# A change to a kernel

A Trainium2 kernel in raw Bass. Each change is traced through the code before it is run; then its result is given, and at the end why.

## The inputs

From the reference program:

~~~python
kernel_name = 'mk_gnn_preln_d1_gnn_r64_c17fb7'
_drawn_inputs = setup_inputs
def setup_inputs(seed: int=0):
    np.random.seed(seed)
    _w = jnp.asarray
    def _rec_inputs():
        import jax
        import jax.numpy as jnp
        _gk = jax.random.key(seed)
        x = -0.0003929 + 0.9999 * jax.random.normal(jax.random.fold_in(_gk, 1), (256, 1024), jnp.float32)
        _s = jax.random.randint(jax.random.fold_in(_gk, 2), (4096,), 0, 256, jnp.int32)
        _d = jax.random.randint(jax.random.fold_in(_gk, 3), (4096,), 0, 256, jnp.int32)
        _loop = jnp.arange(256, dtype=jnp.int32)
        src = jnp.concatenate([_s, _d, _loop])
        dst = jnp.concatenate([_d, _s, _loop])
        _o = jnp.argsort(dst, stable=True)
        src = src[_o]
        dst = dst[_o]
        return (x, src, dst)
    x, src, dst = _rec_inputs()
    def _L0_gnn_setup():
        import jax, jax.numpy as jnp
        import numpy as np
        NH, NO = (64, 192)
        N = NH + NO
        E_HH, E_OO, E_HO = (128, 640, 256)
        E = E_HH + E_OO + E_HO
        D = 1024
        key = jax.random.key(seed)
        ks = jax.random.split(key, 12)
        w = lambda k, s: jax.random.normal(k, s, jnp.float32) * 0.02
        return {'n_f': jax.random.normal(ks[0], (N, D), jnp.float32), 'W_hh': w(ks[1], (2 * D, D)), 'b_hh': jnp.zeros((D,), jnp.float32), 'W_oo': w(ks[2], (2 * D, D)), 'b_oo': jnp.zeros((D,), jnp.float32), 'W_ho': w(ks[3], (2 * D, D)), 'b_ho': jnp.zeros((D,), jnp.float32), 'W_a': w(ks[4], (D, 1)), 'b_a': jnp.zeros((1,), jnp.float32), 'W_hn': w(ks[5], (2 * D, D)), 'b_hn': jnp.zeros((D,), jnp.float32), 'W_on': w(ks[6], (2 * D, D)), 'b_on': jnp.zeros((D,), jnp.float32), 'edge_src': jax.random.randint(ks[7], (E,), 0, N, jnp.int32), 'edge_dst': jax.random.randint(ks[8], (E,), 0, N, jnp.int32)}
    _L0_gnn_all = _L0_gnn_setup()
    _L0_gnn_in = {k: v for k, v in _L0_gnn_all.items() if k in ('W_hh', 'b_hh', 'W_oo', 'b_oo', 'W_ho', 'b_ho', 'W_a', 'b_a', 'W_hn', 'b_hn', 'W_on', 'b_on')}
    del _L0_gnn_all
    return {'x': x, 'src': src, 'dst': dst, 'L0_gnn_W_hh': _L0_gnn_in['W_hh'], 'L0_gnn_b_hh': _L0_gnn_in['b_hh'], 'L0_gnn_W_oo': _L0_gnn_in['W_oo'], 'L0_gnn_b_oo': _L0_gnn_in['b_oo'], 'L0_gnn_W_ho': _L0_gnn_in['W_ho'], 'L0_gnn_b_ho': _L0_gnn_in['b_ho'], 'L0_gnn_W_a': _L0_gnn_in['W_a'], 'L0_gnn_b_a': _L0_gnn_in['b_a'], 'L0_gnn_W_hn': _L0_gnn_in['W_hn'], 'L0_gnn_b_hn': _L0_gnn_in['b_hn'], 'L0_gnn_W_on': _L0_gnn_in['W_on'], 'L0_gnn_b_on': _L0_gnn_in['b_on']}
def setup_inputs(seed=0):
    import zlib
    import numpy as np
    out = dict(_drawn_inputs(seed))
    spreads = {'L0_gnn_b_hh': (0.0, 2.0),
     'L0_gnn_b_oo': (0.0, 2.0),
     'L0_gnn_b_ho': (0.0, 0.8),
     'L0_gnn_b_hn': (0.0, 0.1),
     'L0_gnn_b_on': (0.0, 0.1)}
    factors = {'L0_gnn_W_hh': 21.779, 'L0_gnn_W_oo': 8.0, 'L0_gnn_W_ho': 8.0, 'L0_gnn_W_a': 8.0}
    for name, (base, spread) in spreads.items():
        noise = np.random.default_rng([zlib.crc32(name.encode()), seed]).standard_normal(out[name].shape)
        drawn = base * np.exp(spread * noise) if base else spread * noise
        out[name] = jnp.asarray(drawn.astype(out[name].dtype))
    for name, factor in factors.items():
        out[name] = (out[name] * factor).astype(out[name].dtype)
    return out
~~~

## The kernel

This version passes the check below. Parts that the changes do not touch are left out, as marked.

~~~python
from contextlib import ExitStack
import concourse.bass as bass
from concourse import mybir
ALU = mybir.AluOpType
ACT = mybir.ActivationFunctionType
AX = mybir.AxisListType
F32 = mybir.dt.float32
F32R = mybir.dt.float32r
I32 = mybir.dt.int32
BF16 = mybir.dt.bfloat16
P = 128
BANK = 512
EPS = 1e-5
ABSENT = -3.0e38
MAGIC = 12582912.0
RING = 4
SORTED_RING = 8
WIN = 64
GROUP = 15
RAW = 8
SPLIT = 3
def gnn_kernel(nc, x, src, dst, w_edge, b_edge, w_a, b_a, w_node, b_node, out, e_types, n_first):
    N, D = x.shape
    E = src.shape[0]
    NT = N // P
    KC = D // P
    ET = E // P
    HALVES = D // BANK
    first_tile = [sum(e_types[:i]) // P for i in range(len(e_types))]
    tiles_of = [e // P for e in e_types]
    NTYPE = len(e_types)
    NW = N // WIN
    NB = NW * NW
    CT = tiles_of[2]
    ST = CT + NB - 1
# ... lines 36 to 39 left out
    with ctx:
        def sb(name, shape, dt=F32):
            return ctx.enter_context(nc.sbuf_tensor(name, shape, dt))
        def sem(name):
            return ctx.enter_context(nc.semaphore(name))
# ... lines 45 to 47 left out
        w_raw = sb("w_raw", [P, RAW, D])
# ... lines 49 to 56 left out
        iota_row = sb("iota_row", [P, N])
        iota_win = sb("iota_win", [P, 2, WIN])
        numbers = sb("numbers", [P, SORTED_RING, 2])
        iota_half = sb("iota_half", [P, P], BF16)
        before = sb("before", [P, P], BF16)
        ones = sb("ones", [P, P], BF16)
        scratch = sb("scratch", [P, 2, 2304])
# ... lines 64 to 67 left out
        BC = NB * CT
        member = flat[:, 0:BC // 2].bitcast(BF16)
        earlier = flat[:, BC // 2:BC // 2 + BC]
        totals = flat[:, BC // 2 + BC:BC // 2 + 2 * BC]
        running = flat[:, BC // 2 + 2 * BC:BC // 2 + 3 * BC]
        upto_b = flat[:, 4352:4352 + NB * NB].rearrange("p (b c) -> p b c", b=NB)
        place = flat[:, BC // 2 + 3 * BC:BC // 2 + 4 * BC]
        spread = [flat[:, 2304 * i:2304 * i + GROUP * P // 2].bitcast(BF16).rearrange("p (t q) -> p t q", q=P)
                  for i in range(2)]
        lots = [flat[:, 2304 * i + GROUP * P // 2:2304 * i + GROUP * (P + 2 * ST) // 2].bitcast(BF16)
                .rearrange("p (t a s) -> p t a s", a=2, s=ST) for i in range(2)]
        ends = sb("ends", [P, 2, 2, CT])
        ends_tmp = place[:, 0:6 * CT].rearrange("p (i a t) -> p i a t", i=3, a=2)
        bucket = sb("bucket", [P, 5, CT])
        bucket_tmp = earlier[:, 0:3 * CT].rearrange("p (i t) -> p i t", i=3)
        by_bucket = sb("by_bucket", [P, 10, NB])
# ... lines 84 to 111 left out
        ZERO, DST, SRC = 0, 1, 3
# ... lines 113 to 116 left out
        psum = ctx.enter_context(nc.psum_tensor("psum", [P, 8, BANK], F32))
# ... lines 118 to 120 left out
        def psum2(b):
            return psum[:, b:b + 2, :].rearrange("p a n -> p (a n)")
        def z_tile(b, t):
            nodes = psum[:, b % 2, :].rearrange("p (k t n) -> p k t n", k=2, t=NT)[:, :, t, :]
            return nodes if t else nodes.rearrange("p k (q n) -> p k q n", q=2)
# ... lines 126 to 134 left out
        dve_step = sem("dve_step")
        act_step = sem("act_step")
        pool_step = sem("pool_step")
# ... lines 138 to 149 left out
        hi_ready = sem("hi_ready")
        lo_ready = sem("lo_ready")
        lo_pool = sem("lo_pool")
# ... lines 153 to 160 left out
        gather_done = sem("gather_done")
        logit_ready = sem("logit_ready")
        shi_ready = sem("shi_ready")
        scaled_ready = sem("scaled_ready")
        scatter_done = sem("scatter_done")
        member_ready = sem("member_ready")
        ranks_done = sem("ranks_done")
        ranks_copied = sem("ranks_copied")
        running_ready = sem("running_ready")
        place_ready = sem("place_ready")
        lots_ready = sem("lots_ready")
        spread_ready = sem("spread_ready")
        spread_used = sem("spread_used")
        bucketed_ready = sem("bucketed_ready")
        route_ready = sem("route_ready")
        edgeT_done = sem("edgeT_done")
        edgeT_hi_ready = sem("edgeT_hi_ready")
        edgeT_ready = sem("edgeT_ready")
        biased_z = sem("biased_z")
# ... lines 180 to 208 left out
        OO, HH, HO, HN_H, ON_H, ON_Z, HN_Z = 0, 2, 4, 6, 7, 8, 9
# ... lines 210 to 212 left out
        LATE = len(late_hi)
        def row(v):
            return v.rearrange("(a d) -> a d", a=1).broadcast_to([P, v.shape[0]])
        def bc(a, shape, axis):
            v = a.rearrange("p (u n) -> p u n", u=1) if axis == 2 else a.rearrange("p (n u) -> p n u", u=1)
            return v.broadcast_to(shape)
        def wide(q):
            return hot[:, q, :, :]
        def slot_of(n):
            if n < ON_H * KC:
                return w_hi[:, n % SPLIT, :], w_lo[:, n % SPLIT, :]
            return late_hi[(n - ON_H * KC) % LATE], late_lo[(n - ON_H * KC) % LATE]
        def wait_slot(eng, n):
            if n < ON_H * KC + SPLIT:
                eng.wait_ge(chunk_used, n + 1 - SPLIT)
            elif n < ON_H * KC + LATE:
                eng.wait_ge(gather_done, all_tiles - 1)
            else:
                eng.wait_ge(chunk_used, n + 1 - LATE)
        def by_pool(n):
            s = n // KC
            return s in (ON_H, ON_Z) or (s in (HH, HH + 1, HN_H) and n % 2 == 1)
        def low_taken(n):
            if by_pool(n):
                return lo_pool, sum(by_pool(m) for m in range(n + 1))
            return lo_ready, sum(not by_pool(m) for m in range(n + 1))
        def tiles(eng, first, count, step):
            n = SORTED_RING
            rounds = count // n
            with eng.Fori(0, rounds) as r:
                for j in range(n):
                    step(r * n + (first + j), (first + j) % n)
            for t in range(first + rounds * n, first + count):
                step(t, t % n)
        block = ctx.enter_context(nc.Block())
        @block.sync
        def _(sp):
# ... lines 250 to 253 left out
            def half_matrix(w, half, s):
                for c in range(KC):
                    if s * KC + c >= RAW:
                        sp.wait_ge(*low_taken(s * KC + c - RAW))
                    sp.dma_start(w_raw[:, c % RAW, :], w[bass.ds(half * D + c * P, P), :]).then_inc(w_in[c % RAW], 16)
            for s, (w, half) in enumerate(halves):
                half_matrix(w, half, s)
            for t in range(NT):
                n = len(halves) * KC + t
                sp.wait_ge(*low_taken(n - RAW))
                sp.dma_start(w_raw[:, n % RAW, :], x[t * P:(t + 1) * P, :]).then_inc(w_in[n % RAW], 16)
            sp.wait_ge(out_ready, 1)
            sp.dma_start(out[n_first:P, :], out_sb[n_first:P, 0, :]).then_inc(out_saved, 16)
# ... lines 267 to 272 left out
        def _(pool):
            step = [0]
            def own(ins):
                step[0] += 1
                ins.then_inc(pool_step, 1)
                pool.wait_ge(pool_step, step[0])
            ts, tt = nc.gpsimd.tensor_scalar, nc.gpsimd.tensor_tensor
            own(nc.gpsimd.memset(ident[:, :], 0.0))
            nc.gpsimd.affine_select(out=ident[:, :], in_=ident[:, :], compare_op=ALU.not_equal, fill=1.0, base=0,
                                    pattern=[[-1, P]], channel_multiplier=1).then_inc(consts, 1)
            own(nc.gpsimd.iota(iota_i, pattern=[[1, N]], base=0, channel_multiplier=0))
            nc.gpsimd.tensor_copy(iota_row[:, :], iota_i).then_inc(consts, 1)
            pool.wait_ge(consts, 2)
            nc.gpsimd.tensor_copy(iota_half[:, :], iota_row[:, 0:P])
            nc.gpsimd.tensor_copy(ident_r[:, :], ident[:, :]).then_inc(consts, 1)
# ... lines 288 to 291 left out
            nc.gpsimd.affine_select(out=upto_b, in_=upto_b, compare_op=ALU.is_ge, fill=0.0, base=0,
                                    pattern=[[1, NB], [-1, NB]], channel_multiplier=0).then_inc(consts, 1)
            nc.gpsimd.affine_select(out=before[:, :], in_=before[:, :], compare_op=ALU.is_gt, fill=0.0, base=0,
                                    pattern=[[1, P]], channel_multiplier=-1).then_inc(consts, 1)
# ... lines 296 to 301 left out
            def whole(out_, tmp, in_, scale, shift):
                own(ts(tmp[0], in_, scale, shift, ALU.mult, ALU.add))
                own(ts(tmp[1], tmp[0], MAGIC, None, ALU.add))
                own(ts(out_, tmp[1], -MAGIC, None, ALU.add))
            def summed(out_, a):
                n = a.shape[1]
                while n > 2:
                    n //= 2
                    own(tt(a[:, 0:n, :], a[:, 0:n, :], a[:, n:2 * n, :], ALU.add))
                own(tt(out_, a[:, 0, :], a[:, 1, :], ALU.add))
            pool.wait_ge(ids_ready, 1)
            mine = ids[:, :, first_sorted:ET]
            window, number = ends[:, 0, :, :], ends[:, 1, :, :]
# ... lines 315 to 318 left out
            own(tt(bucket[:, 1, :], bucket[:, 0, :], window[:, 0, :], ALU.add))
            S3 = [P, NB, CT]
            def by_b(a):
                return a.rearrange("p (b t) -> p b t", b=NB)
            for b in range(NB):
                ins = ts(by_b(member)[:, b, :], bucket[:, 1, :], float(b), None, ALU.is_equal)
            ins.then_inc(member_ready, 1)
            pool.wait_ge(ranks_copied, 2)
            pool.wait_ge(running_ready, 1)
            own(tt(running, running, totals, ALU.subtract))
            run, tot = by_b(running), by_b(totals)
            end, count, tb_, upto, first_t, base = (by_bucket[:, i, :] for i in (0, 1, 4, 5, 6, 8))
            own(tt(end, run[:, :, CT - 1], tot[:, :, CT - 1], ALU.add))
            own(tt(count, end, run[:, :, 0], ALU.subtract))
            whole(tb_, (by_bucket[:, 2, :], by_bucket[:, 3, :]), count, 1.0 / P, 0.5 - 0.5 / P)
            S2 = [P, NB, NB]
            own(tt(upto_b, upto_b, bc(tb_, S2, 2), ALU.mult))
            summed(upto, upto_b.rearrange("p b c -> p c b"))
            own(tt(first_t, upto, tb_, ALU.subtract))
            own(ts(by_bucket[:, 7, :], first_t, float(P), None, ALU.mult))
            own(tt(base, by_bucket[:, 7, :], run[:, :, 0], ALU.subtract))
            own(tt(place, earlier, running, ALU.add))
            own(tt(by_b(place), by_b(place), bc(base, S3, 1), ALU.add))
            own(tt(place, place, member, ALU.mult))
            pos, sorted_tile, slot = bucket[:, 2, :], bucket[:, 3, :], bucket[:, 4, :]
            summed(pos, by_b(place))
            whole(sorted_tile, (bucket_tmp[:, 0, :], bucket_tmp[:, 1, :]), pos, 1.0 / P, 0.5 / P - 0.5)
            own(ts(bucket_tmp[:, 2, :], sorted_tile, -float(P), None, ALU.mult))
            own(tt(slot, bucket_tmp[:, 2, :], pos, ALU.add))
            pool.sem_inc(place_ready, 1)
            rf = [route_f[:, i, :] for i in range(7)]
            for b in range(NB):
                ins = ts(route_b[:, b, :], iota_row[0:1, 0:ST], upto[0:1, b:b + 1], None, ALU.is_ge)
            own(ins)
            summed(rf[0], route_b)
            own(ts(rf[1], rf[0], float(NB - 1), None, ALU.min))
            whole(rf[4], (rf[2], rf[3]), rf[1], 1.0 / NW, 0.5 / NW - 0.5)
            own(ts(rf[5], rf[4], -float(NW), None, ALU.mult))
            own(tt(rf[6], rf[5], rf[1], ALU.add))
            ts(rf[0], rf[6], float(D), None, ALU.mult)
            ts(rf[2], rf[4], float(D), float(NW * D), ALU.mult, ALU.add)
            own(ts(rf[3], rf[1], float(WIN), float(4 * BANK), ALU.mult, ALU.add))
            for i, offset in enumerate((rf[0], rf[2], rf[3])):
                ins = nc.gpsimd.tensor_copy(route[:, :, i], offset)
            ins.then_inc(route_ready, 1)
            def low_parts_by_pool(s):
                for n in filter(by_pool, range(s * KC, (s + 1) * KC)):
                    pool.wait_ge(hi_ready, n + 1)
                    tt(slot_of(n)[1], w_raw[:, n % RAW, :], slot_of(n)[0].bitcast(F32), ALU.subtract).then_inc(lo_pool, 1)
            for s in (HH, HH + 1):
                low_parts_by_pool(s)
            pool.wait_ge(chunk_used, (HH + 2) * KC)
            for part, q in ((nfT_hi, slice(0, 4, 3)), (nfT_lo, slice(1, 3))):
                ins = nc.gpsimd.tensor_copy(packed[:, :, q, :],
                                            part[:, 0:KC, 0:P].rearrange("p k (q n) -> p k q n", q=2).bitcast(F32))
            ins.then_inc(packed_ready, 1)
            pool.wait_ge(bucketed_ready, 1)
            pool.wait_ge(scatter_done, first_sorted)
            def carried():
                pool.sem_inc(pool_waited, 1)
            def sorted_hots(r, n):
                if not (isinstance(r, int) and r == 0):
                    pool.wait_ge(shot_ready, r * SORTED_RING)
                    carried()
                nc.gpsimd.tensor_copy(numbers[:, 0:n, :], bucketed[:, :, bass.ds(r * SORTED_RING, n)]
                                      .rearrange("p a t -> p t a")).then_inc(numbers_ready, 1)
                pool.wait_ge(numbers_ready, r + 1)
                carried()
                for j in range(n):
                    if j % 2 == 0 and not (isinstance(r, int) and r == 0):
                        pool.wait_ge(scatter_done, r * SORTED_RING + (first_sorted + min(j + 2, n) - SORTED_RING))
                        carried()
                    for a, part in enumerate((DST, SRC)):
# ... lines 392 to 403 left out
            for i, (rows, t, sums) in enumerate(second_type_rows):
                n = len(halves) * KC + t
                pool.wait_ge(w_in[n % RAW], 16 * (n // RAW + 1))
                pool.wait_ge(relu_done, i + 1)
                if i:
                    pool.wait_ge(out_ready, i)
                tt(out_sb[rows, t, :], sums[rows, :], w_raw[rows, n % RAW, :], ALU.add).then_inc(out_ready, 1)
        @block.scalar
        def _(act):
# ... lines 413 to 424 left out
            def split4(dst_, done, ready, first_bank):
                for k in range(4):
                    act.wait_ge(done, k + 1)
                    nc.scalar.copy(dst_[:, k, :], psum[:, first_bank + k, :]).then_inc(ready, 1)
            def high_parts(s, between={}, first=0, upto=KC):
                for c in range(first, upto):
                    n = s * KC + c
                    act.wait_ge(w_in[n % RAW], 16 * (n // RAW + 1))
                    if n >= SPLIT:
                        wait_slot(act, n)
                    nc.scalar.copy(slot_of(n)[0], w_raw[:, n % RAW, :]).then_inc(hi_ready, 1)
                    if c in between:
                        between[c]()
            def ranks_out():
                act.wait_ge(ranks_done, 1)
                for a, b in ((earlier, 4), (totals, 6)):
                    nc.scalar.copy(a.rearrange("p (i n) -> p i n", i=2), psum[:, b:b + 2, 0:BC // 2]).then_inc(ranks_copied, 1)
            def table_hi(i, end, t):
                if end:
                    act.wait_ge(chunk_used, (OO + 2) * KC)
                else:
                    act.wait_ge(tb_biased, t + 1)
                from_ = psum2(4 + 2 * t) if end else biased[:, t, :]
                nc.scalar.copy(table[:, end, t, 0, :], from_).then_inc(tb_hi, 1)
            def win_table_hi(i, end, t, j):
                if end:
                    act.wait_ge(chunk_used, (HO + 2) * KC)
                else:
                    act.wait_ge(tb_biased, NT + t + 1)
                act.wait_ge(gather_done, first_sorted - 1)
                rows = slice(j * WIN, (j + 1) * WIN)
                from_ = psum2(4 + 2 * t) if end else biased[:, t, :]
                nc.scalar.copy(win_table[rows, end, 2 * t + j, :], from_[rows, :]).then_inc(tb_hi, 1)
            def load_bias(b):
                act.dma_start(bias[:, 0, :], row(b)).then_inc(bias_in, 16)
            def pairs_out(m, upto):
                act.wait_ge(scatter_done, upto)
                for c in range(NT):
                    nc.scalar.copy(pairs[:, c, m, :, :].rearrange("p a n -> p (a n)"), p_pair[c]).then_inc(pairs_ready, 1)
            def transposed(t, b, parts=4, bank=None):
                act.wait_ge(tr_done, t + 1)
                if not isinstance(t, int) or t > 2:
                    act.wait_ge(gather_done, t - 2)
                elif t == 2:
                    act.wait_ge(edgeT_done, 4)
                nc.scalar.copy(hotT[:, b, 0:parts, :].rearrange("p c e -> p (c e)"),
                               (bank or p_tr[b])[:, 0:parts * P]).then_inc(hotT_ready, 1)
# ... lines 472 to 499 left out
            def scaled(t, q):
                act.wait_ge(logit_ready, t + 1)
                nc.scalar.activation(logit_hot[:, q, :], sorted_hot[:, q, DST, :].bitcast(F32), ACT.Copy,
                                     scale=logit[:, q:q + 1]).then_inc(scaled_ready, 1)
            def sorted_step(t, q):
                transposed(t + 1, (q + 1) % 2, 2)
                scaled(t - 1, (q - 1) % SORTED_RING)
# ... lines 507 to 536 left out
            def fold_out(s, bank, rows):
                own_rows = slice(WIN - rows.start, P - rows.start)
                act.wait_ge(chunk_used, (s + 1) * KC)
                nc.scalar.copy(fold[own_rows, :], psum2(bank)[rows, :]).then_inc(folded, 1)
# ... lines 541 to 546 left out
        def _(dve):
            step = [0]
            def own(ins):
                step[0] += 1
                ins.then_inc(dve_step, 1)
                dve.wait_ge(dve_step, step[0])
# ... lines 553 to 563 left out
            dve.wait_ge(sq_ready, NT)
            nc.vector.tensor_scalar(stats[:, 3, :], stats[:, 2, :], 1.0 / D, EPS, ALU.mult, ALU.add).then_inc(var_ready, 1)
            dve.wait_ge(std_ready, 1)
            own(nc.vector.reciprocal(stats[:, 5, :], stats[:, 4, :]))
# ... lines 568 to 570 left out
            own(nc.vector.tensor_tensor(stats[:, 8, :], stats[:, 5, :], stats[:, 6, :], ALU.mult))
            nc.vector.tensor_tensor(stats[:, 9, :], stats[:, 8, :], stats[:, 1, :], ALU.mult).then_inc(norm_ready, 1)
            def split4(dst_lo, dst_hi, hi, ready, first_bank):
                for k in range(4):
                    dve.wait_ge(hi, k + 1)
                    nc.vector.tensor_tensor(dst_lo[:, k, :], psum[:, first_bank + k, :], dst_hi[:, k, :].bitcast(F32),
                                            ALU.subtract).then_inc(ready, 1)
            def low_parts(s, between={}, first=0, upto=KC):
                for c in range(first, upto):
                    n = s * KC + c
                    if not by_pool(n):
                        dve.wait_ge(hi_ready, n + 1)
                        nc.vector.tensor_tensor(slot_of(n)[1], w_raw[:, n % RAW, :], slot_of(n)[0].bitcast(F32),
                                                ALU.subtract).then_inc(lo_ready, 1)
                    if c in between:
                        between[c]()
            def one_hots(t, q):
                if t >= RING:
                    dve.wait_ge(scatter_done, t + (1 - RING))
                for end in range(2):
                    ins = nc.vector.tensor_scalar(wide(q)[:, 2 + end, :], iota_row[:, :], ids[:, end, t:t + 1], None,
                                                  ALU.is_equal)
                ins.then_inc(hot_ready, 1)
            def weighted_sum(z, q):
                nc.vector.scalar_tensor_tensor(out=z, in0=z, scalar=0.0, in1=wa_row[:, :], op0=ALU.max,
                                               op1=ALU.mult, accum_out=logit[:, q:q + 1]).then_inc(logit_ready, 1)
            def scaled(t, q):
                dve.wait_ge(logit_ready, t + 1)
                nc.vector.tensor_scalar(wide(q)[:, 1, :], wide(q)[:, 2, :].bitcast(F32), logit[:, q:q + 1], None,
                                        ALU.mult).then_inc(shi_ready, 1)
                dve.wait_ge(shi_ready, t + 1)
                nc.vector.scalar_tensor_tensor(out=wide(q)[:, 0, :], in0=wide(q)[:, 2, :].bitcast(F32),
                                               scalar=logit[:, q:q + 1], in1=wide(q)[:, 1, :].bitcast(F32),
                                               op0=ALU.mult, op1=ALU.subtract).then_inc(scaled_ready, 1)
            def with_bias(k, s, t, loads=0):
                if t == 0:
                    dve.wait_ge(*((bias_in, 16 * loads) if loads else (small_in, 64)))
                dve.wait_ge(chunk_used, (s + 1) * KC)
                if k:
                    dve.wait_ge(tb_hi, NT)
                nc.vector.tensor_tensor(biased[:, t, :], psum2(2 * t), bias[:, 0, :], ALU.add).then_inc(tb_biased, 1)
            def table_lo(i, end, t):
                dve.wait_ge(tb_hi, NT * i + t + 1)
                nc.vector.tensor_tensor(table[:, end, t, 1, :], psum2(4 + 2 * t) if end else biased[:, t, :],
                                        table[:, end, t, 0, :].bitcast(F32), ALU.subtract).then_inc(tb_lo, 1)
            def win_table_lo(i, end, t, j):
                dve.wait_ge(tb_hi, 4 * (i - 1) + 2 * t + j + 1)
                rows, other = slice(j * WIN, (j + 1) * WIN), slice((1 - j) * WIN, (2 - j) * WIN)
                nc.vector.tensor_tensor(win_table[other, end, 2 * t + j, :], (psum2(4 + 2 * t) if end else biased[:, t, :])[rows, :],
                                        win_table[rows, end, 2 * t + j, :].bitcast(F32),
                                        ALU.subtract).then_inc(tb_lo, 1)
            def running_sums():
                dve.wait_ge(ranks_copied, 2)
                nc.vector.tensor_tensor_scan(running, totals, totals, 0.0, ALU.add, ALU.bypass).then_inc(running_ready, 1)
            def lots_group(g):
                def slots():
                    if g == 0:
                        dve.wait_ge(place_ready, 1)
                    if g >= 2:
                        dve.wait_ge(spread_used, g - 1)
                    for t in range(GROUP):
                        col = slice(g * GROUP + t, g * GROUP + t + 1)
                        ins = nc.vector.tensor_scalar(spread[g % 2][:, t, :], iota_half[:, :], bucket[:, 4, col], None,
                                                      ALU.is_equal)
                    ins.then_inc(spread_ready, 1)
                def numbers_of(a, end):
                    for t in range(GROUP):
                        col = slice(g * GROUP + t, g * GROUP + t + 1)
                        ins = nc.vector.tensor_scalar(lots[g % 2][:, t, a, :], iota_half[:, 0:ST], bucket[:, 3, col],
                                                      ends[:, 1, end, col], ALU.is_equal, ALU.mult)
                    ins.then_inc(lots_ready, 1)
                return slots, lambda: numbers_of(0, 1), lambda: numbers_of(1, 0)
            total = pairs[:, :, :, 0, :]
            count_ = pairs[:, :, :, 1, :]
            means = shifted.rearrange("p c (m n) -> p c m n", m=NTYPE)
            def mean_steps(c, m, i):
                size = (c.stop - c.start) * N
                work = [scratch[:, 1, i * NTYPE * N + j * size:i * NTYPE * N + (j + 1) * size]
                        .rearrange("p (c n) -> p c n", n=N) for j in range(3)]
                tot, cnt, res = total[:, c, m, :], count_[:, c, m, :], means[:, c, m, :]
                return [lambda: own(nc.vector.tensor_scalar(work[0], cnt, 1.0, None, ALU.max)),
                        lambda: own(nc.vector.reciprocal(work[1], work[0])),
                        lambda: own(nc.vector.tensor_tensor(work[2], tot, work[1], ALU.mult)),
                        lambda: own(nc.vector.tensor_scalar(work[0], cnt, 0.0, ABSENT, ALU.is_equal, ALU.mult)),
                        lambda: own(nc.vector.scalar_tensor_tensor(out=res, in0=work[2], scalar=ba_col[:, 0:1],
                                                                   in1=work[0], op0=ALU.add, op1=ALU.add))]
            early = []
            for i, (m, c) in enumerate((m, c) for m in range(2) for c in range(NT)):
                steps = mean_steps(slice(c, c + 1), m, i % 3)
                early += [lambda m=m, a=steps: (dve.wait_ge(pairs_ready, (m + 1) * NT), a[0](), a[1]()),
                          lambda a=steps: (a[2](), a[3](), a[4]())]
            dve.wait_ge(consts, 2)
            group_lots = [lots_group(g) for g in range(CT // GROUP)]
            low_parts(OO, upto=1)
            split4(nfT_lo[:, 0:KC, :].rearrange("p (k a) n -> p k (a n)", a=2),
                   nfT_hi[:, 0:KC, :].rearrange("p (k a) n -> p k (a n)", a=2), hT_hi, hT_lo, 4)
            low_parts(OO, {2: running_sums, 5: lambda: one_hots(0, 0)}, first=1)
            low_parts(OO + 1, {0: lambda: with_bias(0, OO, 0), 1: lambda: with_bias(0, OO, 1),
                               2: lambda: table_lo(0, 0, 0), 3: lambda: table_lo(0, 0, 1),
                               4: group_lots[0][0], 5: group_lots[0][1], 6: group_lots[0][2], 7: group_lots[1][0]})
            split4(edgeT_lo.rearrange("p (k a) e -> p k (a e)", a=4), edgeT_hi.rearrange("p (k a) e -> p k (a e)", a=4),
                   edgeT_hi_ready, edgeT_ready, 0)
            low_parts(HH, {0: group_lots[1][1], 1: lambda: table_lo(1, 1, 0), 2: lambda: table_lo(1, 1, 1),
                           3: group_lots[1][2],
                           4: group_lots[2][0], 5: group_lots[2][1], 6: group_lots[2][2]})
            low_parts(HH + 1, {0: group_lots[3][0], 1: group_lots[3][1], 3: group_lots[3][2]})
            one_hots(1, 1)
            one_hots(2, 2)
            dve.wait_ge(bias_in, 16)
            dve.wait_ge(chunk_used, (HH + 2) * KC)
            nc.vector.tensor_tensor(biased[:, 1, :], pz[0], bias[:, 0, :], ALU.add).then_inc(biased_z, 1)
            dve.wait_ge(biased_z, 1)
            weighted_sum(biased[:, 1, :], 0)
            scaled(0, 0)
            one_hots(3, 3)
# ... lines 686 to 700 left out
            low_parts(HN_H, {1 + 2 * t + j: (lambda t=t, j=j: win_table_lo(3, 1, t, j))
                             for t in range(NT) for j in range(2)})
            dve.wait_ge(chunk_used, (HN_H + 1) * KC)
            first_rows = slice(0, WIN)
            nc.vector.tensor_tensor(biased[first_rows, 0, :], psum2(2)[first_rows, :], bias[first_rows, 1, :],
                                    ALU.add).then_inc(first_kept, 1)
            def sorted_logit(t, q):
                dve.wait_ge(gather_done, t)
                weighted_sum(pz[q % 2], q)
# ... lines 710 to 715 left out
            own(nc.vector.tensor_reduce(small[:, 0, :], shifted, AX.X, ALU.max))
            nc.vector.tensor_scalar(small[:, 1, :], small[:, 0, :], -1.0, None, ALU.mult).then_inc(exp_bias, 1)
            for c in range(NT):
                dve.wait_ge(exp_done, c + 1)
# ... lines 720 to 727 left out
                nc.vector.tensor_scalar(alpha[:, c, :], soft[:, 2, N:2 * N], small[:, 4, c:c + 1], None,
                                        ALU.mult).then_inc(alpha_ready, 1)
            for k in range(4):
                dve.wait_ge(z_hi, 2 * (k + 1))
# ... lines 732 to 737 left out
            def finish(s, rows, t, bank, added, into, folds=0, last=False):
                dve.wait_ge(chunk_used, (s + 1) * KC)
                own(nc.vector.tensor_tensor(into[rows, :], psum2(bank)[rows, :], added[rows, :], ALU.add))
                if folds:
                    dve.wait_ge(folded, folds)
                    own(nc.vector.tensor_tensor(into[rows, :], into[rows, :], fold[rows, :], ALU.add))
                if not last:
                    dve.sem_inc(summed_up, 1)
                    return
                nc.vector.scalar_tensor_tensor(out=out_sb[rows, t, :], in0=into[rows, :], scalar=0.0,
                                               in1=w_raw[rows, (len(halves) * KC + t) % RAW, :], op0=ALU.max, op1=ALU.add).then_inc(out_first, 1)
            dve.wait_ge(bias_in, 48)
            n = len(halves) * KC
            dve.wait_ge(w_in[n % RAW], 16 * (n // RAW + 1))
            dve.wait_ge(kept_folded, 1)
            finish(ON_Z, slice(WIN, P), 0, 4, bias[:, 0, :], second_type_rows[0][2], 1)
# ... lines 754 to 756 left out
        def _(pe):
# ... lines 758 to 771 left out
            pe.wait_ge(hT_lo, 4)
            def product(s, outs, opens, closes, between={}, open_after={}):
                for c in range(KC):
                    w_parts = slot_of(s * KC + c)
                    pe.wait_ge(*low_taken(s * KC + c))
                    for bank, passes in outs:
                        steps = passes(c)
                        if c == 0 and bank in open_after:
                            pe.wait_ge(*open_after[bank])
                        for n, (left, w_low) in enumerate(steps):
                            for h in range(HALVES):
                                ins = nc.tensor.matmul(psum[:, bank + h, :], left, w_parts[w_low][:, h * BANK:(h + 1) * BANK],
                                                       start=(opens and c == 0 and n == 0),
                                                       stop=(closes and c == KC - 1 and n == len(steps) - 1))
                    ins.then_inc(chunk_used, 1)
                    if c in between:
                        between[c]()
            def split_rows(hi, lo):
                return lambda c: [(hi(c), 0), (hi(c), 1), (lo(c), 0)]
            def h_rows(t):
                cols = slice(t * P, (t + 1) * P)
                return split_rows(lambda c: nfT_hi[:, c, cols], lambda c: nfT_lo[:, c, cols])
            def packed_rows(j):
                return lambda c: [(packed[:, c, 2 * j:2 * j + 2, :].rearrange("p q n -> p (q n)"), w_low) for w_low in range(2)]
            def products_of(s, end, between={}):
                product(s, [(4 * end + 2 * t, h_rows(t)) for t in range(NT)], True, True, between)
            def ranks():
                pe.wait_ge(member_ready, 1)
                for b, m in ((4, before), (6, ones)):
                    for h in range(2):
                        ins = nc.tensor.matmul(psum[:, b + h, 0:BC // 2], m[:, :], member[:, h * BC // 2:(h + 1) * BC // 2],
                                               start=True, stop=True)
                ins.then_inc(ranks_done, 1)
            def spread_group(g):
                pe.wait_ge(spread_ready, g + 1)
                pe.wait_ge(lots_ready, 2 * (g + 1))
                for t in range(GROUP):
                    ins = nc.tensor.matmul(p_bucketed[:, 0:2 * ST], spread[g % 2][:, t, :],
                                           lots[g % 2][:, t, :, :].rearrange("p a s -> p (a s)"),
                                           start=(g == 0 and t == 0), stop=(g == CT // GROUP - 1 and t == GROUP - 1),
                                           skip_group_check=True)
                ins.then_inc(spread_used, 1)
            def open_pairs():
                for c in range(NT):
                    for i in range(BANK // P):
                        nc.tensor.matmul(p_pair[c][:, i * P:(i + 1) * P], zeros_r[:, :], zeros_r[:, :],
                                         start=(i == 0), stop=False, skip_group_check=True)
            def transposes(t, q, bank=None):
                b = q % 2
                pe.wait_ge(hot_ready, t + 1)
                if t >= 2:
                    pe.wait_ge(hotT_ready, t - 1)
                for end in range(2):
                    for c in range(NT):
                        j = 2 * end + c
                        ins = nc.tensor.transpose((bank or p_tr[b])[:, j * P:(j + 1) * P].bitcast(F32R),
                                                  wide(q)[:, 2 + end, c * P:(c + 1) * P], ident_r[:, :])
                ins.then_inc(tr_done, 1)
# ... lines 830 to 844 left out
            def scatter(t, q):
                pe.wait_ge(scaled_ready, t + 1)
                for c in range(NT):
                    lhs = wide(q)[:, 3, c * P:(c + 1) * P]
                    nc.tensor.matmul(p_pair[c], lhs, wide(q)[:, 1:3, :].rearrange("p a n -> p (a n)"),
                                     start=False, stop=False, skip_group_check=True)
                    ins = nc.tensor.matmul(p_pair[c][:, 0:N], lhs, wide(q)[:, 0, :],
                                           start=False, stop=False, skip_group_check=True)
                ins.then_inc(scatter_done, 1)
            def first_transposes():
                pe.wait_ge(tb_biased, NT)
                transposes(0, 0, pz[0])
            def edge_features():
                pe.wait_ge(hotT_ready, 1)
                for j in range(2 * KC):
                    end, k = j // KC, j % KC
                    for t in range(NT):
                        ins = nc.tensor.matmul(psum[:, j // 4, (j % 4) * P:(j % 4 + 1) * P],
                                               h_sb[:, t, k * P:(k + 1) * P], hotT[:, 0, 2 * end + t, :].bitcast(F32),
                                               start=(t == 0), stop=(t == NT - 1))
                    if j % 4 == 3:
                        ins.then_inc(edgeT_done, 1)
            products_of(OO, 0, {0: ranks})
            pe.wait_ge(ranks_copied, 2)
            products_of(OO + 1, 1, {3: first_transposes, 5: edge_features})
            pe.wait_ge(edgeT_ready, 4)
            edges = [[(0, split_rows(lambda c, o=o: edgeT_hi[:, o + c, :], lambda c, o=o: edgeT_lo[:, o + c, :]))]
                     for o in (0, KC)]
            product(HH, edges[0], True, False, {1: lambda: spread_group(0), 5: lambda: spread_group(1)})
            product(HH + 1, edges[1], False, True, {1: lambda: spread_group(2), 7: lambda: spread_group(3)})
            pe.wait_ge(tb_lo, 4)
            open_pairs()
            transposes(1, 1)
            pe.wait_ge(bucketed_ready, 1)
            for t in range(1, first_sorted):
                if t + 1 < first_sorted:
                    transposes(t + 1, (t + 1) % RING)
                if t == 3:
                    pe.wait_ge(pairs_ready, NT)
# ... lines 884 to 902 left out
            def load(t, n):
                vals = nc.values_load_multi_w_load_instructions(
                    route[0:1, bass.ds(t - first_sorted, n), :].rearrange("p n i -> p (n i)"),
                    engines=[mybir.EngineType.PE], min_val=0, max_val=2 * NW * D,
                    skip_runtime_bounds_check_because="the sort clamps them")[1]
                limits = [(0, (NW - 1) * D), (NW * D, (2 * NW - 1) * D), (4 * BANK, 4 * BANK + (NB - 1) * WIN)]
                return [[nc.s_assert_within(vals[3 * j + i], *limits[i],
                                            skip_runtime_bounds_check_because="the sort clamps them") for i in range(3)]
                        for j in range(n)]
            def sorted_transposes(t, q):
                b = q % 2
                pe.wait_ge(shot_ready, t + (1 - first_sorted))
                pe.wait_ge(hotT_ready, t - 1)
                for j, part in enumerate((DST, SRC)):
                    twice = sorted_hot[:, q, part:part + 2, :].rearrange("p i n -> p (i n)")
                    ins = nc.tensor.transpose(p_tr[b][:, j * P:(j + 1) * P].bitcast(F32R), twice, ident_r[:, :])
                ins.then_inc(tr_done, 1)
            def sorted_gather(t, q, src_rows, dst_rows, _):
                b = q % 2
                pe.wait_ge(hotT_ready, t + 1)
                pe.wait_ge(logit_ready, t - 1)
                for j, at in enumerate((dst_rows, src_rows)):
                    for h in range(HALVES):
                        ins = nc.tensor.matmul(pz[b][:, h * BANK:(h + 1) * BANK], hotT[:, b, j, :],
                                               win_rows[:, bass.ds(at + h * BANK, BANK)], start=(j == 0), stop=(j == 1))
                ins.then_inc(gather_done, 1)
            def sorted_scatter(t, q, _, __, at):
                pe.wait_ge(scaled_ready, t + 1)
                sums = psum[:, :, :].rearrange("p b n -> p (b n)")[:, bass.ds(at, WIN)]
                nc.tensor.matmul(sums[0:WIN, :], logit_hot[:, q, :], sorted_hot[:, q, SRC, :].bitcast(F32),
                                 start=False, stop=False, skip_group_check=True)
                nc.tensor.matmul(sums, sorted_hot[:, q, ZERO:DST + 1, :].rearrange("p i n -> p (i n)"),
                                 sorted_hot[:, q, SRC, :], start=False, stop=False,
                                 skip_group_check=True).then_inc(scatter_done, 1)
            def sorted_round(first, q0, n, lead):
                routes = load(first - lead, min(4, lead + n))
                for j in range(n):
                    t, q = first + j, (q0 + j) % SORTED_RING
                    sorted_transposes(t + 1, (q + 1) % SORTED_RING)
                    sorted_gather(t, q, *routes[lead + j])
                    if len(routes) == lead + j + 1 < lead + n:
                        routes += load(t + 1, min(4, n - 1 - j))
                    if lead:
                        sorted_scatter(t - lead, (q - lead) % SORTED_RING, *routes[j])
# ... lines 947 to 968 left out
            def z_of(b):
                if b >= 2:
                    pe.wait_ge(z_lo, b - 1)
                for k in range(2 * b, 2 * b + 2):
                    for s_tile in range(NT):
                        ins = nc.tensor.matmul(psum[:, b % 2, (k % 2) * N:(k % 2 + 1) * N],
                                               h_sb[:, s_tile, k * P:(k + 1) * P], alphaT[:, s_tile, :],
                                               start=(s_tile == 0), stop=(s_tile == NT - 1))
                ins.then_inc(z_done, 1)
            def z_split(b):
                pe.wait_ge(z_lo, b + 1)
# ... lines 980 to 987 left out
_INS = ["x", "src", "dst", "L0_gnn_W_hh", "L0_gnn_b_hh", "L0_gnn_W_oo", "L0_gnn_b_oo", "L0_gnn_W_ho", "L0_gnn_b_ho",
        "L0_gnn_W_a", "L0_gnn_b_a", "L0_gnn_W_hn", "L0_gnn_b_hn", "L0_gnn_W_on", "L0_gnn_b_on"]
def kernel(**inputs):
# ... lines 991 to 996 left out
    for name in _INS:
        a = _np.ascontiguousarray(inputs[name])
        arrays[f"in_{name}"] = a
        ap[name] = nc.dram_tensor(f"in_{name}", a.shape, _mybir.dt.from_np(a.dtype), kind="ExternalInput").ap()
    shape = tuple(inputs["x"].shape)
    out = nc.dram_tensor("out_0", shape, _mybir.dt.float32, kind="ExternalOutput").ap()
# ... lines 1003 to 1010 left out
~~~

## The check

Each version is built for the chip and then run in the instruction-level simulator with its race detector on. The run must end, and the outputs must be finite and agree with the reference within bounds. A version can fail by a data race, a semaphore race, a deadlock, NaN or inf, wrong values, a read of memory that it has not written, or a refusal by the build. The simulator fills memory that was never written with NaN and refuses most reads of bytes that still belong to an earlier tile.

## Change 1, to the kernel above

~~~diff
--- before.py
+++ after.py
@@ -167,6 +167,8 @@
         ranks_done = sem("ranks_done")
         ranks_copied = sem("ranks_copied")
         running_ready = sem("running_ready")
+        base_ready = sem("base_ready")
+        places_ready = sem("places_ready")
         place_ready = sem("place_ready")
         lots_ready = sem("lots_ready")
         spread_ready = sem("spread_ready")
@@ -231,7 +233,7 @@
                 eng.wait_ge(chunk_used, n + 1 - LATE)
         def by_pool(n):
             s = n // KC
-            return s in (ON_H, ON_Z) or (s in (HH, HH + 1, HN_H) and n % 2 == 1)
+            return s in (ON_H, ON_Z) or (s in (HH, HH + 1, HN_H) and n % 2 == 1) or (s == OO + 1 and n % KC >= KC // 2)
         def low_taken(n):
             if by_pool(n):
                 return lo_pool, sum(by_pool(m) for m in range(n + 1))
@@ -337,15 +339,20 @@
             own(tt(first_t, upto, tb_, ALU.subtract))
             own(ts(by_bucket[:, 7, :], first_t, float(P), None, ALU.mult))
             own(tt(base, by_bucket[:, 7, :], run[:, :, 0], ALU.subtract))
-            own(tt(place, earlier, running, ALU.add))
-            own(tt(by_b(place), by_b(place), bc(base, S3, 1), ALU.add))
-            own(tt(place, place, member, ALU.mult))
+            pool.sem_inc(base_ready, 1)
+            pool.wait_ge(places_ready, 1)
             pos, sorted_tile, slot = bucket[:, 2, :], bucket[:, 3, :], bucket[:, 4, :]
-            summed(pos, by_b(place))
+            summed(pos, by_b(place)[:, 0:NB // 2, :])
             whole(sorted_tile, (bucket_tmp[:, 0, :], bucket_tmp[:, 1, :]), pos, 1.0 / P, 0.5 / P - 0.5)
             own(ts(bucket_tmp[:, 2, :], sorted_tile, -float(P), None, ALU.mult))
             own(tt(slot, bucket_tmp[:, 2, :], pos, ALU.add))
             pool.sem_inc(place_ready, 1)
+            def low_parts_by_pool(s):
+                for n in filter(by_pool, range(s * KC, (s + 1) * KC)):
+                    pool.wait_ge(hi_ready, n + 1)
+                    tt(slot_of(n)[1], w_raw[:, n % RAW, :], slot_of(n)[0].bitcast(F32), ALU.subtract).then_inc(lo_pool, 1)
+            for s in (OO + 1, HH, HH + 1):
+                low_parts_by_pool(s)
             rf = [route_f[:, i, :] for i in range(7)]
             for b in range(NB):
                 ins = ts(route_b[:, b, :], iota_row[0:1, 0:ST], upto[0:1, b:b + 1], None, ALU.is_ge)
@@ -361,12 +368,6 @@
             for i, offset in enumerate((rf[0], rf[2], rf[3])):
                 ins = nc.gpsimd.tensor_copy(route[:, :, i], offset)
             ins.then_inc(route_ready, 1)
-            def low_parts_by_pool(s):
-                for n in filter(by_pool, range(s * KC, (s + 1) * KC)):
-                    pool.wait_ge(hi_ready, n + 1)
-                    tt(slot_of(n)[1], w_raw[:, n % RAW, :], slot_of(n)[0].bitcast(F32), ALU.subtract).then_inc(lo_pool, 1)
-            for s in (HH, HH + 1):
-                low_parts_by_pool(s)
             pool.wait_ge(chunk_used, (HH + 2) * KC)
             for part, q in ((nfT_hi, slice(0, 4, 3)), (nfT_lo, slice(1, 3))):
                 ins = nc.gpsimd.tensor_copy(packed[:, :, q, :],
@@ -622,6 +623,15 @@
             def running_sums():
                 dve.wait_ge(ranks_copied, 2)
                 nc.vector.tensor_tensor_scan(running, totals, totals, 0.0, ALU.add, ALU.bypass).then_inc(running_ready, 1)
+            def places():
+                S3 = [P, NB, CT]
+                place_b = place.rearrange("p (b t) -> p b t", b=NB)
+                own(nc.vector.tensor_tensor(place, earlier, running, ALU.add))
+                dve.wait_ge(base_ready, 1)
+                own(nc.vector.tensor_tensor(place_b, place_b, bc(by_bucket[:, 8, :], S3, 1), ALU.add))
+                own(nc.vector.tensor_tensor(place, place, member, ALU.mult))
+                nc.vector.tensor_tensor(place[:, 0:BC // 2], place[:, 0:BC // 2], place[:, BC // 2:BC],
+                                        ALU.add).then_inc(places_ready, 1)
             def lots_group(g):
                 def slots():
                     if g == 0:
@@ -633,13 +643,17 @@
                         ins = nc.vector.tensor_scalar(spread[g % 2][:, t, :], iota_half[:, :], bucket[:, 4, col], None,
                                                       ALU.is_equal)
                     ins.then_inc(spread_ready, 1)
-                def numbers_of(a, end):
-                    for t in range(GROUP):
-                        col = slice(g * GROUP + t, g * GROUP + t + 1)
-                        ins = nc.vector.tensor_scalar(lots[g % 2][:, t, a, :], iota_half[:, 0:ST], bucket[:, 3, col],
-                                                      ends[:, 1, end, col], ALU.is_equal, ALU.mult)
-                    ins.then_inc(lots_ready, 1)
-                return slots, lambda: numbers_of(0, 1), lambda: numbers_of(1, 0)
+                group = slice(g * GROUP, (g + 1) * GROUP)
+                S = [P, GROUP, ST]
+                dst_lots, src_lots = lots[g % 2][:, :, 0, :], lots[g % 2][:, :, 1, :]
+                def in_tile():
+                    own(nc.vector.tensor_tensor(dst_lots, bc(iota_row[:, 0:ST], S, 2), bc(bucket[:, 3, group], S, 1),
+                                                ALU.is_equal))
+                def lot_numbers():
+                    nc.vector.tensor_tensor(src_lots, dst_lots, bc(ends[:, 1, 0, group], S, 1), ALU.mult)
+                    nc.vector.tensor_tensor(dst_lots, dst_lots, bc(ends[:, 1, 1, group], S, 1),
+                                            ALU.mult).then_inc(lots_ready, 1)
+                return slots, in_tile, lot_numbers
             total = pairs[:, :, :, 0, :]
             count_ = pairs[:, :, :, 1, :]
             means = shifted.rearrange("p c (m n) -> p c m n", m=NTYPE)
@@ -664,16 +678,16 @@
             low_parts(OO, upto=1)
             split4(nfT_lo[:, 0:KC, :].rearrange("p (k a) n -> p k (a n)", a=2),
                    nfT_hi[:, 0:KC, :].rearrange("p (k a) n -> p k (a n)", a=2), hT_hi, hT_lo, 4)
-            low_parts(OO, {2: running_sums, 5: lambda: one_hots(0, 0)}, first=1)
+            low_parts(OO, {2: running_sums, 3: lambda: one_hots(0, 0), 6: places}, first=1)
             low_parts(OO + 1, {0: lambda: with_bias(0, OO, 0), 1: lambda: with_bias(0, OO, 1),
                                2: lambda: table_lo(0, 0, 0), 3: lambda: table_lo(0, 0, 1),
-                               4: group_lots[0][0], 5: group_lots[0][1], 6: group_lots[0][2], 7: group_lots[1][0]})
+                               4: lambda: (group_lots[0][0](), group_lots[0][1](), group_lots[0][2](), group_lots[1][0]()),
+                               7: lambda: (group_lots[1][1](), group_lots[1][2]())})
             split4(edgeT_lo.rearrange("p (k a) e -> p k (a e)", a=4), edgeT_hi.rearrange("p (k a) e -> p k (a e)", a=4),
                    edgeT_hi_ready, edgeT_ready, 0)
-            low_parts(HH, {0: group_lots[1][1], 1: lambda: table_lo(1, 1, 0), 2: lambda: table_lo(1, 1, 1),
-                           3: group_lots[1][2],
-                           4: group_lots[2][0], 5: group_lots[2][1], 6: group_lots[2][2]})
-            low_parts(HH + 1, {0: group_lots[3][0], 1: group_lots[3][1], 3: group_lots[3][2]})
+            low_parts(HH, {1: lambda: table_lo(1, 1, 0), 2: lambda: table_lo(1, 1, 1),
+                           3: group_lots[2][0], 5: group_lots[2][1], 6: group_lots[2][2], 7: group_lots[3][0]})
+            low_parts(HH + 1, {1: group_lots[3][1], 3: group_lots[3][2]})
             one_hots(1, 1)
             one_hots(2, 2)
             dve.wait_ge(bias_in, 16)
@@ -804,7 +818,7 @@
                 ins.then_inc(ranks_done, 1)
             def spread_group(g):
                 pe.wait_ge(spread_ready, g + 1)
-                pe.wait_ge(lots_ready, 2 * (g + 1))
+                pe.wait_ge(lots_ready, g + 1)
                 for t in range(GROUP):
                     ins = nc.tensor.matmul(p_bucketed[:, 0:2 * ST], spread[g % 2][:, t, :],
                                            lots[g % 2][:, t, :, :].rearrange("p a s -> p (a s)"),
@@ -870,8 +884,8 @@
             pe.wait_ge(edgeT_ready, 4)
             edges = [[(0, split_rows(lambda c, o=o: edgeT_hi[:, o + c, :], lambda c, o=o: edgeT_lo[:, o + c, :]))]
                      for o in (0, KC)]
-            product(HH, edges[0], True, False, {1: lambda: spread_group(0), 5: lambda: spread_group(1)})
-            product(HH + 1, edges[1], False, True, {1: lambda: spread_group(2), 7: lambda: spread_group(3)})
+            product(HH, edges[0], True, False, {1: lambda: spread_group(0), 3: lambda: spread_group(1)})
+            product(HH + 1, edges[1], False, True, {1: lambda: spread_group(2), 6: lambda: spread_group(3)})
             pe.wait_ge(tb_lo, 4)
             open_pairs()
             transposes(1, 1)
~~~

### Trace

1. The diff, hunk by hunk.
 - Two semaphores, `base_ready` and `places_ready`.
 - `by_pool` also takes the chunks of `OO + 1` with `n % KC >= 4`, so n = 12..15. This touches `lo_pool` and `lo_ready` counts.
 - Pool drops three `place` operations, signals `base_ready`, waits for `places_ready`, and sums only the first NB/2 buckets of `place`. `low_parts_by_pool` moves ahead of the route work and gains `OO + 1`.
 - DVE gains `places()`, touching `place`, `earlier`, `running`, `by_bucket[:, 8, :]`, `member`.
 - `numbers_of` becomes `in_tile` and `lot_numbers`, with one `lots_ready` increment per group in place of two.
 - The DVE schedule: `one_hots(0, 0)` moves to c = 3 of OO, `places` is at c = 6, and the groups are regrouped.
 - PE waits `lots_ready >= g + 1`. Spread groups 1 and 3 move to c = 3 and c = 6.

2. Sizes. D = 1024 gives KC = 8; N = 256 gives NW = 4, NB = 16. ET = 8448/128 = 66. The schedule uses four groups of 15, so CT is taken as 60, BC = 960, ST = 75. In `flat`: `member` 0..480, `earlier` 480..1440, `totals` 1440..2400, `running` 2400..3360, `place` 3360..4320, `upto_b` 4352..4608. These regions are disjoint, which agrees with 2 * 2304 = 4608.

3. Low-part counts. For n = 12, `low_taken` gives `lo_pool` 1, for n = 15 it gives 4, and for n = 17 it gives 5. Pool issues OO + 1 first, then HH, HH + 1, so the order matches the count. DVE skips n = 12..15 but still runs `between[c]`. The slot overwrite in `slot_of(12)[1]` follows `hi_ready >= 13`, and ACT raised that after `wait_slot` (`chunk_used >= 10`), so the old reader of slot 0, chunk 9, is done. This closes.

4. Can Pool and DVE block each other? Pool waits `places_ready`; DVE reaches `places` in OO at c = 6 and there waits `base_ready`, which Pool raises before its wait. Pool's way to `base_ready` needs `ranks_copied` and `running_ready`, and DVE raises the latter at c = 2. No cycle appears. DVE's group 0 then waits `place_ready`, which Pool raises before its OO + 1 low parts. PE needs those only from chunk 12. The order is consistent.

5. Lots groups. `in_tile` is wrapped in `own`, so `dst_lots` is complete before `lot_numbers`. The first instruction there reads `dst_lots` for `src_lots`; the second rewrites it in place on the same engine. PE waits one increment per group. Group 2's slots at HH c = 3 wait `spread_used >= 1`, met by spread group 0 after PE chunk c = 1 of HH. Group 3's slots at HH c = 7 wait `spread_used >= 2`, met after PE chunk c = 3. The old `numbers_of` used the same predicate, (iota == tile) * number; the values are the same in bf16 output. No fault here.

6. Now the bytes of `places()`. Its first line is `own(nc.vector.tensor_tensor(place, earlier, running, ALU.add))`. Who last writes `running` before that read? DVE writes it in `running_sums`: `tensor_tensor_scan(running, totals, totals, 0.0, ALU.add, ALU.bypass).then_inc(running_ready, 1)`, an inclusive sum. Pool then writes it: `pool.wait_ge(ranks_copied, 2)`, `pool.wait_ge(running_ready, 1)`, `own(tt(running, running, totals, ALU.subtract))`, making it exclusive. In the earlier code the sum `place = earlier + running` stood on Pool after that subtraction.

7. Is the DVE read ordered after Pool's subtraction? The wait `dve.wait_ge(base_ready, 1)` stands one line below the read, so it does not cover it. Between `running_sums` (c = 2) and `places` (c = 6) DVE runs low parts 3..6 and `one_hots(0, 0)`. The low parts wait `hi_ready` 4..7; `one_hots` with t = 0 < RING waits nothing.

8. Could `hi_ready` carry Pool's progress indirectly? ACT's copy waits `w_in` and, from n = 3, `chunk_used >= n - 2`, so at most 4. PE's chunks 0..3 wait `lo_ready`, and `ranks` waits `member_ready`, which Pool raises before the subtraction. After the subtraction and before `base_ready`, Pool's printed increments go only to `pool_step`, which the printed lines use only inside Pool's own `own`. Its next public signals, `place_ready` and `lo_pool`, come after `places_ready` and cannot precede `places`. Part of ACT's body is left out; nothing printed there waits on `pool_step`. No path orders the two.

9. The reverse order is also missing: Pool's subtraction waits `running_ready` only, which precedes the DVE read. So Pool may write 2400..3360 of `flat` before, during or after the DVE read. The Trainium skill's architecture page says engines run in parallel and are synchronised only through semaphores, so unsynced access to the same memory is a hazard. DVE's same-engine read after the scan has no wait on `running_ready` either: the VectorE page warns that such a read needs a semaphore, though intervening DVE operations lie between here.

10. The rest of `places`. The base add follows `base_ready`, raised after `own(tt(base, ...))`, so `by_bucket[:, 8, :]` is written. `member` was complete before `ranks_copied`. `ends_tmp` shares bytes with `place`; its writers on Pool come before `member_ready` as far as printed, and `ranks_copied` follows that. The halving 960 to 480 matches `by_b(place)[:, 0:8, :]`, and `summed` folds 8 to 2, then one add. `bucket_tmp` in `earlier` is written only after `places_ready`. These close.

11. Weighing. The fault is the read of `running` ahead of `base_ready`, unordered with Pool's in-place subtraction on every schedule. If DVE reads first, `place` also gets inclusive sums and the positions come out wrong, but the unordered access is met before any output comparison. The forecast is a data race on `running` between DVE and Pool.

Verdict before the run: it fails with a data race (chance of passing: 4 in 100).

### Result

The version failed with a data race.

~~~text
RaceCondition: Single-core race (core 0)
READ(scratch) without proper synchronization with prior op WRITE(scratch) which is Pool instruction #47, but this READ is only synchronized with Pool instructions through #46.
Prior Instruction I-281 :  PL TensorTensor wait:S[running_ready]>=1 out=[dt.float32@scratch_set+2400:[[4608, 128], [1, 960]]] in=[dt.float32@scratch_set+2400:[[4608, 128], [1, 960]], dt.float32@scratch_set+1440:[[4608, 128], [1, 960]]] op=AluOpType.subtract  update:S[pool_step]++1
Current Instruction I-1040 : DVE TensorTensor out=[dt.float32@scratch_set+3360:[[4608, 128], [1, 960]]] in=[dt.float32@scratch_set+480:[[4608, 128], [1, 960]], dt.float32@scratch_set+2400:[[4608, 128], [1, 960]]] op=AluOpType.add  update:S[dve_step]++1
~~~

## Trying a fix

Step 7 found it: I-281 is Pool's subtraction into `running` (scratch 2400), Pool #47; I-1040 is the first addition of `places`, synchronised only through #46. The repair must put the existing `base_ready` wait before that read; no other printed read has this slip.

~~~diff
--- before.py
+++ after.py
@@ -627,6 +627,6 @@
                 S3 = [P, NB, CT]
                 place_b = place.rearrange("p (b t) -> p b t", b=NB)
+                dve.wait_ge(base_ready, 1)
                 own(nc.vector.tensor_tensor(place, earlier, running, ALU.add))
-                dve.wait_ge(base_ready, 1)
                 own(nc.vector.tensor_tensor(place_b, place_b, bc(by_bucket[:, 8, :], S3, 1), ALU.add))
                 own(nc.vector.tensor_tensor(place, place, member, ALU.mult))
~~~

Pool raises `base_ready` after its own completion waits, so the subtraction is finished and `running` is exclusive when DVE reads it. No count changes. The wait already stood in `places`, and Pool reaches the signal after `running_ready` from chunk 2, so no new cycle appears. The remaining risk is a fault hidden behind the race, in the regrouped lots or in left-out lines, such as the place of the route buffers. A pass is likely. Chance of passing: 87 in 100.

The patched version passed the check.

The run confirms that with the `base_ready` wait ahead of the first addition the whole check passes; the patched version was not run on a chip. The patch cures the fault and keeps the rest of the change. It gives up the overlap of that addition with Pool's work after the subtraction up to `base`, since the wait covers more than the subtraction alone. A signal raised right after the subtraction's own wait would also have ordered the read, so the existing wait was one choice and not the only one. The printed lines show no other place to mend.

## Why change 1 failed

The deciding rule is in the Trainium skill's architecture page: engines run in parallel and only semaphores order them. A wait protects the reads behind it, not the one in front. In the passing kernel the sum also ran on Pool, behind the subtraction's own wait, which `own` supplied through `pool_step`. The result on a chip could be wrong: an early read adds inclusive instead of exclusive sums and yields wrong positions (not run).

The trace in hindsight. Steps 6 and 7 decided it: the earlier order on Pool, then the wait standing one line below the read. Step 8 closed the indirect path through `hi_ready`; it rested partly on ACT lines left out, and the message settles that no order existed. Step 2 inferred CT = 60 from four groups; the message's 960 columns and offsets 480, 1440, 2400 and 3360 confirm it. Step 10 on `ends_tmp` also leaned on left-out writers, and the patched version's pass shows no race there. Step 9's second doubt, the DVE read after its own scan, is met in the patched version: Pool raises `base_ready` only after `running_ready`, which the scan raises on completion. Step 9 names `running_ready` as the subtraction's only wait; Pool also waits for `ranks_copied` before it, which precedes the DVE read too, so the conclusion holds. Recounted: `hi_ready` 4 to 7, `chunk_used` at most 4, `lo_pool` 1, 4 and 5.

To carry over. When part of a chain moves to another engine, list every access that stays behind to the bytes that the moved part reads or writes, except, outside PSUM, where both only read. Each such pair needs an order by semaphores, direct or through other engines: a read must come after the write whose result it needs, and a later write must come after the read.
